# A change to a kernel

A Trainium2 kernel in raw Bass. Each change is traced through the code before it is run; then its result is given, and at the end why.

## The inputs

The reference program's inputs, by name, type and shape:

~~~text
x: float32 [2, 2048, 512]
ctx_1024: float32 [2, 128, 512]
mask_Bx1x1xS2_ik0: int32 [2, 1, 1, 128]
L0_xattn_W_out: float32 [512, 512]
L0_ffn_proj_w: float32 [6, 512]
L0_ffn_anchors: float32 [6, 6]
L0_ffn_routing_temp: float32 []
L0_ffn_w1: float32 [6, 512, 256]
L0_ffn_w2: float32 [6, 256, 512]
~~~

## The kernel

This version passes the check below. Parts that the changes do not touch are left out, as marked.

~~~python
from contextlib import ExitStack
import concourse.bass as bass
from concourse import mybir
ALU = mybir.AluOpType
ACT = mybir.ActivationFunctionType
AX = mybir.AxisListType
F32 = mybir.dt.float32
F32R = mybir.dt.float32r
U32 = mybir.dt.uint32
I32 = mybir.dt.int32
P = 128
HEADS, HD = 16, 32
EXPERTS, HID = 6, 256
LN_EPS = 1e-5
QUANT_TEMP = 0.3
MASKED = 1e20
def xattn_moe(nc, x, ctx_in, mask, w_out, proj_w, anchors, routing_temp, w1, w2, out):
    batches, seq, emb = x.shape
    keys = ctx_in.shape[1]
    kchunks = emb // P
    hpg = P // HD
    blk = 4 * P
    nblk = batches * seq // blk
    ntile = nblk * 4
    blk_per_batch = seq // blk
    scale = float(emb) ** -0.5
# ... lines 27 to 56 left out
    with ctx:
        ctx.enter_context(nc.allow_non_contiguous_dma(reason="one mask value to a partition"))
        base = -(-nc.sbuf_base // 64) * 64
        cursor = [base]
        def size_of(shape):
            n = 4
            for s in shape[1:]:
                n *= s
            return -(-n // 64) * 64
# ... lines 66 to 69 left out
        ident = sb("ident", [P, P])
# ... lines 71 to 75 left out
        earlier = sb("earlier", [P, P])
# ... lines 77 to 98 left out
        xin = sb("xin", [P, 4, emb])
        qT2 = sb("qT2", [P, kchunks, blk])
        xn = sb("xn", [P, 2, emb])
        w2L_base = cursor[0]
        kfT = sb("kfT", [P, batches, kchunks, P])
# ... lines 104 to 106 left out
        selT = sb("selT", [P, batches, kchunks, P], F32R)
# ... lines 108 to 119 left out
        qT, prob = [qT0, qT1, qT2], [prob0, prob1]
        less = sb("less", [P, blk])
        nmax = sb("nmax", [P, 2, 4, HEADS])
        st1 = sb("st1", [P, 4, 6])
        mv1 = sb("mv1", [P, 4, 2])
        vare1 = sb("vare1", [P, 4, 1])
        rstd1 = sb("rstd1", [P, 4, 1])
        mrs1 = sb("mrs1", [P, 4, 1])
        nmr1 = sb("nmr1", [P, 4, 1])
        att_end = cursor[0]
        atL = sb("atL", [P, 2, kchunks, blk], F32R)
        x2_base = cursor[0]
# ... lines 132 to 137 left out
        woH = sb("woH", [P, kchunks, emb], F32R)
        woL = sb("woL", [P, kchunks, emb], F32R)
# ... lines 140 to 166 left out
        spare = cursor[0]
        maski = sb("maski", [P, batches, 1], I32)
        m01 = sb("m01", [P, batches, 1])
        bias = sb("bias", [P, batches, 1])
# ... lines 171 to 173 left out
        un01 = sb("un01", [P, batches, 1])
        pickk = sb("pickk", [P, batches, 1])
        pjraw = sb("pjraw", [EXPERTS, emb])
        cursor[0] = att_end
        kmask = sb("kmask", [P, batches, emb])
# ... lines 179 to 184 stand in the diff
        w1L = sb("w1L", [P, EXPERTS, kchunks, HID], F32R)
        w2L = sb("w2L", [P, EXPERTS, halves, emb], F32R)
        w1H = sb("w1H", [P, EXPERTS, kchunks, HID], F32R)
        w2H = sb("w2H", [P, EXPERTS, halves, emb], F32R)
        cursor[0] = spare
# ... lines 190 to 210 left out
        assert cursor[0] <= nc.sbuf_usable_end
        cursor[0] = att_end
# ... lines 213 to 217 left out
        assert cursor[0] <= x2_base
        cursor[0] = x2_base
        x2t = sb("x2t", [P, RX, emb])
        assert cursor[0] <= mid_base
        cursor[0] = mid_base
        xg = sb("xg", [P, 4, emb])
        ysb = sb("ysb", [P, 2, emb])
        assert cursor[0] <= turned_base
        cursor[0] = turned_base
        yg = sb("yg", [P, RY, 2, emb])
        assert cursor[0] <= exp_end
# ... lines 229 to 236 stand in the diff
        def out_bank(n, t):
            return I_OUT if n < INSIDE else B_OUT + t
        def t2_bank(n):
# ... lines 240 to 243 left out
        B_X, B_UP, B_H, B_Y = 0, 2, 4, 6
        def sem(name):
            return ctx.enter_context(nc.semaphore(name))
        def sems(name, n):
            return [sem(f"{name}{k}") for k in range(n)]
        s_key, s_load = sem("s_key"), sem("s_load")
        s_ident, s_const, s_row1 = sem("s_ident"), sem("s_const"), sem("s_row1")
        s_set, s_gap = sem("s_set"), sem("s_gap")
        s_kmask, s_cnt, s_pickb, s_pickd, s_kfill, s_selk = (
            sem("s_kmask"), sem("s_cnt"), sem("s_pickb"), sem("s_pickd"), sem("s_kfill"), sem("s_selk"))
        s_ktr, s_kT, s_kftr, s_kfT, s_seltr, s_selT = (
            sem("s_ktr"), sem("s_kT"), sem("s_kftr"), sem("s_kfT"), sem("s_seltr"), sem("s_selT"))
        s_woT, s_woH, s_woL = sem("s_woT"), sem("s_woH"), sem("s_woL")
        s_pjT, s_pj = sem("s_pjT"), sem("s_pj")
        s_pool, s_dve = sem("s_pool"), sem("s_dve")
        x_in = sems("x_in", 4)
        st_done, mv_done = sem("st_done"), sem("mv_done")
        rstd_done, xn_done = sem("rstd_done"), sem("xn_done")
        xt1_ready, qT_done = sem("xt1_ready"), sem("qT_done")
        mx_ready, mx_done = sem("mx_ready"), sem("mx_done")
        nmh_done, nml_done = sem("nmh_done"), sem("nml_done")
        mt_ready, mt_done = sem("mt_ready"), sem("mt_done")
        sc_ready, exp_done = sem("sc_ready"), sem("exp_done")
        pv_done, sums_ready, den_done, rec_done, newton_done, less_done, raw_done, at_done = (
            sem("pv_done"), sem("sums_ready"), sem("den_done"), sem("rec_done"), sem("newton_done"), sem("less_done"),
            sem("raw_done"), sem("at_done"))
        xr_in, atH_done, atL_done = sems("xr_in", 4), sem("atH_done"), sem("atL_done")
        out_ready, add_done = sem("out_ready"), sem("add_done")
        st2_done, mv2_done, rs2_done, xn2_done = sem("st2_done"), sem("mv2_done"), sem("rs2_done"), sem("xn2_done")
        nmr2_done, zp_ready, zp_done = sem("nmr2_done"), sem("zp_ready"), sem("zp_done")
        t2_ready, t2_done = sem("t2_ready"), sem("t2_done")
        x2_out = sems("x2_out", 2)
        th = sem("th")
        z_ready, q_done, rt, qa_done, ldif_done, lexp_done, wsel_done, slot_done, w_done = (
            sem("z_ready"), sem("q_done"), sem("rt"), sem("qa_done"), sem("ldif_done"), sem("lexp_done"), sem("wsel_done"),
            sem("slot_done"), sem("w_done"))
        sel_done, pl, pl_ready, used_done, place_done, share_done, scattered = (
            sem("sel_done"), sem("pl"), sem("pl_ready"), sem("used_done"), sem("place_done"), sem("share_done"),
            [sems(f"scattered{p}_", 4) for p in range(2)])
        s_zero, pad_zero, s_pos, tb, pad_ready, tab_done = sem("s_zero"), sem("pad_zero"), sem("s_pos"), sem("tb"), sem("pad_ready"), sem("tab_done")
        wr_in, wH_done, wL_done = sems("wr_in", 2 * EXPERTS), sem("wH_done"), sem("wL_done")
        xg_in = sems("xg_in", 4)
        xt_ready, xh_done, xl_done = sem("xt_ready"), sem("xh_done"), sem("xl_done")
        up_ready, gel_done, ht_ready, hh_done, hl_done = (
            sem("up_ready"), sem("gel_done"), sem("ht_ready"), sem("hh_done"), sem("hl_done"))
        y_ready, yc_done, ya_done, y_out = sem("y_ready"), sem("yc_done"), sem("ya_done"), sems("y_out", 2)
        lst_done, lst_turned, yrow_done = sem("lst_done"), sem("lst_turned"), sem("yrow_done")
        yg_in, x2t_in, o_out = sems("yg_in", RY), sems("x2t_in", RD), sems("o_out", RD)
        half_done, cmb_done = sem("half_done"), sem("cmb_done")
        block = ctx.enter_context(nc.Block())
        def after(eng, semaphore, count):
            if not isinstance(count, int) or count > 0:
                eng.wait_ge(semaphore, count)
        def apart(eng, tick):
            eng.sem_inc(tick, 1)
        def live(v, n):
            return not isinstance(v, int) or 0 <= v < n
        L_LOAD, L_STAT, L_XN, L_XT, L_TOK, L_MT, L_KEY, L_PV, L_DIV = -3, -1, 0, 1, 5, 9, 10, 11, 12
# ... lines 302 to 313 stand in the diff
            for s in range(L_LOAD, S_LAST + 1):
                body(s)
        def quarter(s):
            return (s - L_MID) // 4, (s - L_MID) % 4
        def rows_turned(s):
            w = s - L_MID - 4 - L_T2
            return w, 1 if s < S_LAST else 2
        S_END = L_KEY + ntile
# ... lines 322 to 345 left out
        assert TABLE + 4 < TPI * (T1 // TPI) and L_DN + ONE_Y > TABLE + 4
# ... lines 347 to 356 left out
            s = TILES_OF[0] + 9 + c
            return s if s < SLOTS and TILES_OF[c // 4] < tiles else None
# ... lines 359 to 365 stand in the diff
            for b in range(batches):
                sp.dma_start(maski[:, b, :], mask[b, 0, :, :].rearrange("a k -> k a")).then_inc(s_key, 16)
            def setup():
                sp.dma_start(woraw[:], w_out.rearrange("(c p) d -> p c d", p=P)).then_inc(s_load, 16)
                sp.dma_start(pjraw[:], proj_w).then_inc(s_load, 16)
                sp.dma_start(anc[:], anchors.partition_broadcast(P)).then_inc(s_load, 16)
                sp.dma_start(temp[:], routing_temp.partition_broadcast(P)).then_inc(s_load, 16)
# ... lines 373 to 394 left out
            def attention(s):
                if s == L_KEY + 4 * (nblk - 2):
                    sp.wait_ge(xn_done, ntile)
                    sp.wait_ge(xt1_ready, ntile)
                    sp.wait_ge(sc_ready, hpg * 4 * (nblk - 2))
                    for e in range(EXPERTS):
                        load_w1(e)
                if s == L_KEY + 4 * (nblk - 1):
                    sp.wait_ge(mx_ready, ntile)
                    sp.wait_ge(sc_ready, hpg * 4 * (nblk - 1))
                    sp.wait_ge(mt_ready, nblk)
                    for e in range(4):
                        load_w2(e)
                if s == S_END:
                    sp.wait_ge(sc_ready, hpg * ntile)
                    for e in range(4, EXPERTS):
                        load_w2(e)
                w = s - L_LOAD
                if live(w, ntile):
                    n, t = w // 4, w % 4
                    after(sp, xn_done, w - 3)
                    sp.dma_start(xin[:, t, :], x_t[n, t, :, :]).then_inc(x_in[t], 16)
                if s == 0:
                    setup()
                if s == L_ROWS:
                    sp.wait_ge(at_done, 1)
                w = s - L_ROWS
                if live(w, ntile):
                    load_row(w // 4, w % 4)
                w = s - L_MID
                if live(w, ntile):
                    store_rows(w // 4, w % 4)
                if s == S_LAST:
                    for w in range(S_LAST + 1 - L_ROWS, ntile):
                        load_row(w // 4, w % 4)
# ... lines 430 to 494 left out
        def _(pool):
            nc.gpsimd.memset(ident[:], 0.0).then_inc(s_ident, 1)
            pool.wait_ge(s_ident, 1)
            nc.gpsimd.affine_select(out=ident[:], in_=ident[:], compare_op=ALU.not_equal, fill=1.0, base=0,
# ... lines 499 to 505 left out
            nc.gpsimd.memset(selk[:], 0.0).then_inc(s_row1, 1)
            nc.gpsimd.memset(nmhl[:], 0.0).then_inc(s_row1, 1)
            pool.wait_ge(s_row1, 2)
            for g in range(kchunks):
                rows_g = selk[:, :, g, :].rearrange("p b (h r) -> p b h r", h=hpg)[:, :, :, 2 * g:2 * g + 2]
                nc.gpsimd.memset(rows_g, 1.0).then_inc(s_row1, 1)
            ones_at = nmhl[:].rearrange("p n t (h r) -> p (n t h) r", h=hpg)[:, :, R_BIAS:R_BIAS + 2]
            nc.gpsimd.memset(ones_at, 1.0).then_inc(s_row1, 1)
# ... lines 514 to 520 stand in the diff
                    pool.wait_ge(s_gap, 3)
                    for c in range(kchunks):
# ... lines 523 to 535 stand in the diff
                    nc.gpsimd.iota(rank01[:], pattern=[[1, 2]], base=0, channel_multiplier=0,
                                   allow_small_or_imprecise_dtypes=True).then_inc(s_pos, 1)
                    nc.gpsimd.iota(used[:, 0, :], pattern=[[region, EXPERTS]], base=0, channel_multiplier=0,
                                   allow_small_or_imprecise_dtypes=True).then_inc(s_pos, 1)
                    nc.gpsimd.memset(nextexp[:], 1.0).then_inc(s_pos, 1)
                    pool.wait_ge(s_pos, 8)
                    wraps = nextexp[:].rearrange("p (c e) -> p c e", e=EXPERTS)[:, :, 0:1]
                    nc.gpsimd.memset(wraps, 1.0 - EXPERTS).then_inc(s_pos, 1)
                    pool.wait_ge(s_pos, 9)
                    nc.gpsimd.memset(nextexp[:, 0:1], 0.0).then_inc(s_pos, 1)
            def row_factors(n):
                if live(n, nblk):
# ... lines 548 to 550 left out
                    nc.gpsimd.tensor_scalar(vare2[:], mv2[:, :, 1:2], LN_EPS, None, ALU.add).then_inc(rs2_done, 1)
# ... lines 552 to 565 left out
            def attention(s):
# ... lines 567 to 648 left out
        def _(act):
            nc.scalar.preload_act_table_set("natural_log_exp_and_others")
            for b in range(batches):
# ... lines 652 to 670 stand in the diff
                    nc.scalar.activation(projT[:, :, 0:EXPERTS],
                                         ps[:, B_WT, 0:kchunks * EXPERTS].rearrange("p (k e) -> p k e", k=kchunks),
                                         ACT.Copy).then_inc(s_pj, 1)
            def normalise(n, t):
                if live(n, nblk):
                    act.wait_ge(nmr2_done, n + 1)
                    act.wait_ge(x2_out[n % 2], 64 * (n // 2 + 1))
                    nc.scalar.activation(x2[:, n % 4, t, :], x2[:, n % 4, t, :], ACT.Identity, bias=nmr2[:, t, :],
                                         scale=rstd2[:, t, :]).then_inc(xn2_done, 1)
            def rows_out(n, t):
                if live(n, nblk):
                    act.wait_ge(t2_ready, 4 * n + t + 1)
                    after(act, zp_ready, n)
                    nc.scalar.activation(x2T[:, t, :, :],
                                         ps[:, t2_bank(n), :].rearrange("p (k t) -> p k t", k=kchunks), ACT.Copy)\
                      .then_inc(t2_done, 1)
            def upper(z, e):
                wH, wL = (w1H, w1L) if z == 0 else (w2H, w2L)
                act.wait_ge(wr_in[EXPERTS * z + e], 16)
                act.wait_ge(sc_ready, hpg * ntile)
# ... lines 691 to 696 left out
                nc.scalar.activation(wH[:, e, :, :], wL[:, e, :, :].bitcast(F32), ACT.Copy).then_inc(wH_done, 1)
            def logits_part(n):
                if live(n, nblk):
                    act.wait_ge(zp_ready, n + 1)
                    after(act, z_ready, n)
                    nc.scalar.activation(zpart[:], ps[:, z_bank(n), :], ACT.Copy).then_inc(zp_done, 1)
            def squash(n):
                if live(n, nblk):
                    act.wait_ge(z_ready, n + 1)
                    after(act, qa_done, n)
                    nc.scalar.activation(qr[:], ps[:, z_bank(n), 0:4 * 6].rearrange("p (t d) -> p t d", t=4), ACT.Exp if n + 2 < INSIDE else ACT.Tanh,
                                         scale=(2.0 if n + 2 < INSIDE else 1.0) / QUANT_TEMP).then_inc(q_done, 1)
            def exponentials(n):
                if live(n, nblk):
# ... lines 711 to 716 stand in the diff
                if live(u, ntile):
                    n, g = unit(u)
                    act.wait_ge(at_done, u + 1)
                    after(act, out_ready, 4 * (n - 1))
                    nc.scalar.activation(atH[:, n % 2, g, :], atT[:, u % 2, :], ACT.Copy).then_inc(atH_done, 1)
                v = s - L_KEY
                if live(v, ntile):
                    for h in range(hpg):
# ... lines 725 to 737 stand in the diff
                        rows_out(w // 4, w % 4)
                if (s - L_MT) % kchunks == 0 and live((s - L_MT) // kchunks, nblk):
                    n = (s - L_MT) // kchunks
                    act.wait_ge(mt_ready, n + 1)
                    after(act, sc_ready, hpg * kchunks * (n - 1))
                    nc.scalar.activation(mT[:, n % 2, :], ps[:, B_MT, :], ACT.Copy).then_inc(mt_done, 1)
                d = s - L_PV
                if live(d, ntile):
# ... lines 746 to 749 left out
                    nc.scalar.activation(rden[:, d % 2, :], rden[:, d % 2, :], ACT.Exp, scale=-1.0).then_inc(rec_done, 1)
# ... lines 751 to 754 left out
                if q == 2:
                    squash(i - 2)
# ... lines 757 to 770 stand in the diff
                if q == 1:
                    logits_part(i - 2)
                if q == 3:
# ... lines 774 to 780 stand in the diff
            for e in UPPER_LAST:
                upper(*e)
            def experts(i):
                for k in range(TPI):
# ... lines 785 to 793 left out
                    if live(w, tiles):
                        act.wait_ge(xt_ready, w + 1)
                        after(act, up_ready, w - 1)
                        nc.scalar.activation(xgH[:, p, :, :], ps[:, B_X + p, :].rearrange("p (k t) -> p k t", k=kchunks),
                                             ACT.Copy).then_inc(xh_done, 1)
# ... lines 799 to 804 left out
                    if live(w, tiles):
                        act.wait_ge(ht_ready, w + 1)
                        after(act, y_ready, w - 1)
                        nc.scalar.activation(hH[:, p, :, :], ps[:, B_H + p, 0:HID].rearrange("p (j t) -> p j t", j=halves),
                                             ACT.Copy).then_inc(hh_done, 1)
                    w, p, n = tl(i, k, L_DN)
                    if live(w, tiles) and w >= BY_ACT:
                        act.wait_ge(y_ready, w + 1)
                        after(act, y_out[p], 16 * n)
                        nc.scalar.activation(ysb[:, p, :], ps[:, y_bank(w, p), :], ACT.Copy).then_inc(ya_done, 1)
# ... lines 815 to 819 left out
        def _(dve):
            dve.wait_ge(s_key, 16 * (1 + batches))
            chain = [0]
            def link(ins):
# ... lines 824 to 829 stand in the diff
            link(nc.vector.tensor_scalar(bias[:], m01[:], -1.0, MASKED, ALU.add, ALU.mult))
            link(nc.vector.tensor_scalar(un01[:], m01[:], -1.0, 1.0, ALU.mult, ALU.add))
            dve.wait_ge(s_cnt, 1)
            link(nc.vector.scalar_tensor_tensor(pickk[:], ps[:, B_CNT, 0:batches].unsqueeze(2), 0.0, m01[:],
                                                ALU.is_equal, ALU.mult))
            link(nc.vector.scalar_tensor_tensor(eff[:], ps[:, B_CNT, batches:2 * batches].unsqueeze(2), 0.0, bias[:],
# ... lines 836 to 841 stand in the diff
            for b in range(batches):
                rows_b = selk[:, b, :, :].rearrange("p g (h r) -> p (g h) r", h=hpg)
                nc.vector.tensor_copy(rows_b[:, :, R_BIAS:R_BIAS + 1], bhi[:, b, :].unsqueeze(1).to_broadcast([P, HEADS, 1]))\
# ... lines 845 to 866 stand in the diff
            def maxima(v, heads):
                n, g = unit(v)
                dve.wait_ge(mx_ready, v + 1)
# ... lines 870 to 876 stand in the diff
                def link(ins, k):
                    ins.then_inc(th, 1)
                    dve.wait_ge(th, 3 * n + k)
                link(nc.vector.tensor_scalar(qr[:], qr[:], 1.0, None, ALU.add), 1)
                link(nc.vector.reciprocal(qr[:], qr[:]), 2)
                link(nc.vector.tensor_scalar(qr[:], qr[:], -2.0, 1.0, ALU.mult, ALU.add), 3)
# ... lines 883 to 885 left out
            def router_logits(n):
# ... lines 887 to 899 left out
                nc.vector.tensor_tensor(ldif[:], lgs[:], lmax[:].unsqueeze(2).to_broadcast([P, 4, EXPERTS]),
                                        ALU.subtract).then_inc(ldif_done, 1)
# ... lines 902 to 928 left out
            def shares_rows(n):
# ... lines 930 to 937 left out
                nc.vector.tensor_reduce(place[:, 4 * n:4 * n + 4, :], pslot[:].rearrange("p k t e -> p t k e"),
                                        axis=AX.X, op=ALU.add).then_inc(slot_done, 1)
# ... lines 940 to 942 left out
            def shares_gates(n):
# ... lines 944 to 952 left out
                nc.vector.tensor_reduce(share[:, 4 * n:4 * n + 4, :], pwgt[:].rearrange("p k t e -> p t k e"),
                                        axis=AX.X, op=ALU.add).then_inc(share_done, 1)
# ... lines 955 to 1030 left out
            def rows_to_tiles():
# ... lines 1032 to 1041 left out
                tabled(nc.vector.tensor_tensor(change[:, 1:n], flat[:, 1:n], flat[:, 0:n - 1], ALU.subtract))
            def rows_of_tokens(n):
                if live(n, nblk):
# ... lines 1045 to 1049 left out
                    tabled(nc.vector.tensor_reduce(moved[:], within[:], axis=AX.X, op=ALU.add))
                    nc.vector.tensor_tensor(y_row[:, 4 * n:4 * n + 4, :].rearrange("p t k -> p (t k)"), mine, moved[:], ALU.add)                      .then_inc(yrow_done, 1)
# ... lines 1052 to 1054 left out
                nc.vector.tensor_copy(tab_col[0:1, L_DN + at:L_DN + at + n], ps[0:1, bank, P:P + n]).then_inc(tab_done, 1)
            def lower(z, e):
                wH, wL = (w1H, w1L) if z == 0 else (w2H, w2L)
# ... lines 1058 to 1079 stand in the diff
                    choices(i - 2)
                if live(v, ntile):
                    maxima(v, TOKEN_ORDER)
                if q == 0 and live(i - 3, nblk):
                    shares_rows(i - 3)
                if q == 1 and live(i - 3, nblk):
# ... lines 1086 to 1091 stand in the diff
                    after(dve, less_done, d - 1)
                    nc.vector.tensor_tensor(newton[:, d % 2, :], ps[:, B_DEN, :], rden[:, d % 2, :], ALU.mult)\
                      .then_inc(newton_done, 1)
# ... lines 1095 to 1106 left out
                if s == S_LAST:
                    shares(i - 2)
                if (i, q) == (blk_per_batch + 2, 3):
# ... lines 1110 to 1116 stand in the diff
                if t == 3:
                    moments(INSIDE)
                for e in LOWER_LAST[t]:
                    lower(*e)
            def put_together(c):
# ... lines 1122 to 1124 left out
                nc.vector.scalar_tensor_tensor(x, yg[:, c % RY, 0, :], share[:, c, 0:1], x, ALU.mult, ALU.add).then_inc(half_done, 1)
                dve.wait_ge(half_done, c + 1)
                nc.vector.scalar_tensor_tensor(x, yg[:, c % RY, 1, :], share[:, c, 1:2], x, ALU.mult, ALU.add).then_inc(cmb_done, 1)
            def experts(i):
                for k in range(TPI):
# ... lines 1130 to 1133 left out
                    if live(w, tiles):
                        dve.wait_ge(xh_done, w + 1)
                        nc.vector.tensor_tensor(xgL[:, p, :, :], ps[:, B_X + p, :].rearrange("p (k t) -> p k t", k=kchunks),
                                                xgH[:, p, :, :], ALU.subtract).then_inc(xl_done, 1)
                    w, p, n = tl(i, k, L_HT)
                    if live(w, tiles):
                        dve.wait_ge(hh_done, w + 1)
                        nc.vector.tensor_tensor(hL[:, p, :, :], ps[:, B_H + p, 0:HID].rearrange("p (j t) -> p j t", j=halves),
                                                hH[:, p, :, :], ALU.subtract).then_inc(hl_done, 1)
# ... lines 1143 to 1172 left out
        def _(pe):
            mm = nc.tensor.matmul
# ... lines 1175 to 1177 left out
            mm(ps[:, B_CNT, 0:batches], earlier[:], m01[:].rearrange("p b z -> p (b z)"), start=True, stop=True)
            mm(ps[:, B_CNT, batches:2 * batches], allones[:], m01[:].rearrange("p b z -> p (b z)"), start=True, stop=True)\
                .then_inc(s_cnt, 1)
            for b in range(batches):
                pe.wait_ge(s_kmask, b + 1)
                for g in range(kchunks):
                    last = nc.tensor.transpose(ps[:, B_KT + b, g * P:(g + 1) * P], kmask[:, b, g * P:(g + 1) * P], ident[:])
                last.then_inc(s_ktr, 1)
# ... lines 1186 to 1197 stand in the diff
                    for g in range(kchunks):
# ... lines 1199 to 1240 stand in the diff
                n, g = unit(v)
                b = batch_of(n)
                after(pe, exp_done, hpg * v)
                i, q = quarter(v + L_KEY - 1)
                if q == 1 and live(i - 2, nblk):
                    pe.wait_ge(zp_done, i - 1)
                if q == 2 and live(i - 2, nblk):
# ... lines 1248 to 1253 stand in the diff
                pe.wait_ge(mt_done, n + 1)
                for h in range(hpg):
                    r = h * HD
                    mm(ps[:, B_SC + h, :], kT[r:r + HD, b, g, :], qT[n % 3][r:r + HD, g, :], start=True, stop=False)
                for h in range(hpg):
                    r = h * HD
                    mm(ps[:, B_SC + h, :], selT[r:r + R_BIAS + 2, b, g, :], mT[r:r + R_BIAS + 2, n % 2, :], start=False, stop=True)\
                        .then_inc(sc_ready, 1)
            def project(n, t):
                if live(n, nblk):
# ... lines 1264 to 1268 left out
                    elif t == 0:
                        pe.wait_ge(exp_done, hpg * ntile)
                        pe.wait_ge(qT_done, ntile)
# ... lines 1272 to 1276 left out
                    for g in range(kchunks):
                        mm(o, h[:, g, :], woH[:, g, :], start=(g == 0), stop=False)
                        mm(o, h[:, g, :], woL[:, g, :], start=False, stop=False)
                        last = mm(o, l[:, g, :], woH[:, g, :], start=False, stop=(g == kchunks - 1))
                    last.then_inc(out_ready, 1)
            def rows_transposed(n, t):
                if live(n, nblk):
# ... lines 1284 to 1289 left out
                    for c in range(kchunks):
                        last = nc.tensor.transpose(ps[:, t2_bank(n), c * P:(c + 1) * P], x2[:, n % 4, t, c * P:(c + 1) * P],
                                                   ident[:])
                    last.then_inc(t2_ready, 1)
            def logits_part(n):
                if live(n, nblk):
# ... lines 1296 to 1300 left out
                    for c in range(kchunks):
                        last = mm(ps[c * HD:(c + 1) * HD, z_bank(n), :], projT[:, c, :], x2T[:, :, c, :], start=True, stop=True)
                    last.then_inc(zp_ready, 1)
            def logits(n):
                if live(n, nblk):
                    pe.wait_ge(zp_done, n + 1)
                    after(pe, used_done, n)
                    for t in range(4):
                        last = mm(ps[:, z_bank(n), t * EXPERTS:(t + 1) * EXPERTS], zpart[:, t * P:(t + 1) * P], fold[:],
                                  start=True, stop=True)
                    last.then_inc(z_ready, 1)
            def prefix(n):
                if live(n, nblk):
# ... lines 1314 to 1319 left out
                    for t in range(4):
                        last = mm(ps[:, b, PL0 + (t + 1) * EXPERTS:PL0 + 5 * EXPERTS].rearrange("p (t e) -> p t e", e=EXPERTS),
                                  allones[:].bitcast(F32R), sel[:, t:t + 1, :].bitcast(F32R).to_broadcast([P, 4 - t, EXPERTS]), start=False, stop=(t == 3))
                    last.then_inc(pl_ready, 1)
            def turn_list(bank, count):
                pe.wait_ge(lst_done, count)
                for z in range(2):
                    last = nc.tensor.transpose(ps[0:1, bank, z * P:(z + 1) * P], lst[:, z:z + 1], ident[:])
                last.then_inc(lst_turned, 1)
            def attention(s):
                k = s - L_KEY
                def unit_left(heads):
                    if live(k, ntile):
                        pe.wait_ge(exp_done, hpg * k + heads)
                if live(k, ntile):
                    scores_by_key(k)
                a = s - L_TOK
                if live(a, ntile):
                    scores_by_token(a)
                w = s - L_XT
                if live(w, ntile):
# ... lines 1341 to 1349 stand in the diff
                    unit_left(I_T2 + 1)
                    rows_transposed(w // 4, w % 4)
                if (s - L_MT) % kchunks == 0 and live((s - L_MT) // kchunks, nblk):
                    n = (s - L_MT) // kchunks
                    pe.wait_ge(nml_done, n + 1)
                    unit_left(B_MT + 1)
                    for t in range(4):
                        last = nc.tensor.transpose(ps[:, B_MT, t * P:(t + 1) * P], nmhl[:, n % 2, t, :], ident[:])
                    last.then_inc(mt_ready, 1)
                v = s - L_PV
                if live(v, ntile):
                    pe.wait_ge(exp_done, hpg * (v + 1))
                    if live(a, ntile):
                        pe.wait_ge(mx_done, hpg * a + TOKEN_ORDER.index(B_DEN - B_MX) + 1)
                    after(pe, newton_done, v)
                    for h in range(hpg):
                        last = mm(ps[h * HD:(h + 1) * HD, B_DEN, :], ones[:], prob[v % 2][:, h, :], start=True, stop=True)
                    last.then_inc(sums_ready, 1)
# ... lines 1368 to 1375 left out
                if i >= 0:
                    unit_left(I_OUT + 1)
# ... lines 1378 to 1381 left out
                if live(v, ntile):
                    b, g = batch_of(unit(v)[0]), unit(v)[1]
                    if live(a, ntile):
                        pe.wait_ge(mx_done, hpg * a + TOKEN_ORDER.index(B_NUM - B_MX) + 1)
                    after(pe, raw_done, v)
                    for h in range(hpg):
                        c = g * P + h * HD
                        last = mm(ps[h * HD:(h + 1) * HD, B_NUM, :], ctok[:, b, c:c + HD], prob[v % 2][:, h, :],
                                  start=True, stop=True)
                    last.then_inc(pv_done, 1)
# ... lines 1392 to 1398 stand in the diff
            pe.wait_ge(mx_done, hpg * ntile)
            pe.wait_ge(tab_done, 2)
# ... lines 1401 to 1404 left out
            def experts(i):
# ... lines 1406 to 1409 left out
                for k in range(TPI):
# ... lines 1411 to 1419 left out
                    if live(w, tiles):
# ... lines 1421 to 1423 left out
                        for c in range(kchunks):
                            last = nc.tensor.transpose(ps[:, B_X + p, c * P:(c + 1) * P], xg[:, r, c * P:(c + 1) * P], ident[:])
                        last.then_inc(xt_ready, 1)
# ... lines 1427 to 1430 left out
                    if live(w, tiles):
# ... lines 1432 to 1435 left out
                        for c in range(kchunks):
# ... lines 1437 to 1439 left out
                            last = mm(o, xgH[:, p, c, :], w1l[:, cols], start=False, stop=(c == kchunks - 1))
                        last.then_inc(up_ready, 1)
                    w, p, n = tl(i, k, L_HT)
                    if live(w, tiles):
                        pe.wait_ge(gel_done, w + 1)
                        after(pe, hl_done, w - 1)
                        for c in range(halves):
                            last = nc.tensor.transpose(ps[:, B_H + p, c * P:(c + 1) * P], gel[:, p, c * P:(c + 1) * P], ident[:])
                        last.then_inc(ht_ready, 1)
                    w, p, n = tl(i, k, L_DN)
                    if live(w, tiles):
# ... lines 1451 to 1459 left out
                        for c in range(halves):
# ... lines 1461 to 1463 left out
                            last = mm(o, hH[:, p, c, :], w2l[:, cols], start=False, stop=(c == halves - 1))
# ... lines 1465 to 1489 left out
~~~

## The check

Each version is built for the chip and then run in the instruction-level simulator with its race detector on. The run must end, and the outputs must be finite and agree with the reference within bounds. A version can fail by a data race, a semaphore race, a deadlock, NaN or inf, wrong values, a read of memory that it has not written, or a refusal by the build. The simulator fills memory that was never written with NaN and refuses most reads of bytes that still belong to an earlier tile.

## Change 1, to the kernel above

~~~diff
--- before.py
+++ after.py
@@ -179,6 +179,8 @@
         kfill = sb("kfill", [P, batches, emb])
         pickb = sb("pickb", [P, batches, P])
         selk = sb("selk", [P, batches, kchunks, P])
+        assert cursor[0] <= x2_base + size_of([P, 4, emb])
+        cursor[0] = x2_base + 3 * size_of([P, 4, emb])
         woraw = sb("woraw", [P, kchunks, emb])
         assert cursor[0] <= mid_base
         cursor[0] = w1L_base
@@ -229,8 +231,9 @@
         ps = ctx.enter_context(nc.psum_tensor("ps", [P, 8, 512], F32))
         B_SC, B_XT, B_MT, B_MX, B_NUM, B_DEN = 0, 0, 3, 4, 6, 7
         TOKEN_ORDER = (3, 2, 0, 1)
-        B_CNT, B_SEL, B_WT, B_FILL, B_KT = 2, 2, 2, 4, 6
+        B_CNT, B_SEL, B_WT, B_FILL, B_KT = 2, 2, 1, 4, 6
         B_OUT = 0
+        SOON = 5
         INSIDE, I_OUT, I_T2, I_Z = nblk - 1, 2, 1, 3
         B_LATE = 7
         B_LIST = 5
@@ -302,12 +305,16 @@
         L_SPLIT, L_MID = L_DIV + 1, L_DIV + 5
         L_ROWS, L_T2 = L_MID - 2, 1
         S_LAST = L_MID + 4 * INSIDE - 1
-        def token_bank(h):
-            return B_MX + h
+        def token_bank(v, h):
+            return (B_MX if v >= SOON or v % 2 == 0 else B_SC) + h
+        def turned_bank(w):
+            v = w + L_XT - L_TOK
+            return B_XT if v <= 0 or v + 1 >= SOON else token_bank(v - 1, TOKEN_ORDER[0])
         def rows_twice(s):
             return rows_turned(s)[1] == 2
         def unit(v):
             return v // kchunks, v % kchunks
+        assert SOON == L_KEY - L_TOK
         def batch_of(n):
             return n // blk_per_batch
         def attention_loop(body):
@@ -359,7 +366,7 @@
         def puts(s):
             return [c for c in range(ntok) if put_slot(c) == s]
         N_SETUP_LOADS = 4
-        WT0 = 2
+        WT0 = L_KEY
         @block.sync
         def _(sp):
             sp.dma_start(ctok[:], ctx_in.rearrange("b k d -> k b d")).then_inc(s_key, 16)
@@ -514,7 +521,7 @@
             pool.wait_ge(s_const, 1)
             pool.wait_ge(s_row1, 3 + kchunks)
             def setup(s):
-                if s == 1:
+                if s == 4:
                     nc.gpsimd.memset(ones[:], 1.0).then_inc(s_gap, 1)
                     nc.gpsimd.memset(projT[:], 0.0).then_inc(s_gap, 1)
                     nc.gpsimd.memset(fold[:], 0.0).then_inc(s_gap, 1)
@@ -523,13 +530,13 @@
                         nc.gpsimd.affine_select(out=fold[:], in_=fold[:], compare_op=ALU.not_equal, fill=1.0, base=-HD * c,
                                                 pattern=[[-1, EXPERTS]], channel_multiplier=1).then_inc(s_gap, 1)
                         pool.wait_ge(s_gap, 4 + c)
-                if s == 2:
+                if s == 5:
                     nc.gpsimd.memset(tri[:], 0.0).then_inc(s_const, 1)
                     pool.wait_ge(s_const, 2)
                     nc.gpsimd.affine_select(out=tri[:], in_=tri[:], compare_op=ALU.is_ge, fill=1.0, base=0,
                                             pattern=[[-1, EXPERTS], [1, EXPERTS]], channel_multiplier=0).then_inc(s_const, 1)
                     nc.gpsimd.memset(zeros[:], 0.0).then_inc(s_zero, 1)
-                if s == 3:
+                if s == 6:
                     nc.gpsimd.memset(sel[:, 4, :], 0.0).then_inc(s_pos, 1)
                     nc.gpsimd.iota(slotno[:], pattern=[[0, 1]], base=0, channel_multiplier=1,
                                    allow_small_or_imprecise_dtypes=True).then_inc(s_pos, 1)
@@ -652,19 +659,21 @@
                 act.wait_ge(s_ktr, b + 1)
                 nc.scalar.activation(kT[:, b, :, :], ps[:, B_KT + b, :].rearrange("p (g k) -> p g k", g=kchunks), ACT.Copy)\
                   .then_inc(s_kT, 1)
-            for b in range(batches):
-                act.wait_ge(s_kftr, b + 1)
-                nc.scalar.activation(kfT[:, b, :, :], ps[:, B_FILL + b, :].rearrange("p (g k) -> p g k", g=kchunks), ACT.Copy)\
-                  .then_inc(s_kfT, 1)
-            for b in range(batches):
-                act.wait_ge(s_seltr, b + 1)
-                nc.scalar.activation(selT[:, b, :, :], ps[:, B_SEL + b, :].rearrange("p (g k) -> p g k", g=kchunks), ACT.Copy)\
-                  .then_inc(s_selT, 1)
+            def filled_keys():
+                for b in range(batches):
+                    act.wait_ge(s_kftr, b + 1)
+                    nc.scalar.activation(kfT[:, b, :, :], ps[:, B_FILL + b, :].rearrange("p (g k) -> p g k", g=kchunks), ACT.Copy)\
+                      .then_inc(s_kfT, 1)
+            def selectors():
+                for b in range(batches):
+                    act.wait_ge(s_seltr, b + 1)
+                    nc.scalar.activation(selT[:, b, :, :], ps[:, B_SEL + b, :].rearrange("p (g k) -> p g k", g=kchunks), ACT.Copy)\
+                      .then_inc(s_selT, 1)
             def setup(s):
                 c = s - WT0
                 if 0 <= c < kchunks:
                     act.wait_ge(s_woT, c + 1)
-                    nc.scalar.activation(woH[:, c, :], ps[:, B_WT + c % 2, :], ACT.Copy).then_inc(s_woH, 1)
+                    nc.scalar.activation(woH[:, c, :], ps[:, B_WT, :], ACT.Copy).then_inc(s_woH, 1)
                 if c == kchunks:
                     act.wait_ge(s_pjT, 1)
                     act.wait_ge(s_gap, 3)
@@ -711,6 +720,14 @@
                     act.wait_ge(ldif_done, n + 1)
                     after(act, wsel_done, n)
                     nc.scalar.activation(lexp[:], ldif[:], ACT.Exp).then_inc(lexp_done, 1)
+            def rows_normalised(w):
+                if live(w, ntile):
+                    n, t = w // 4, w % 4
+                    act.wait_ge(rstd_done, 4 * w + 4)
+                    act.wait_ge(x_in[t], 16 * (n + 1))
+                    after(act, xt1_ready, w - 1)
+                    nc.scalar.activation(xn[:, w % 2, :], xin[:, t, :], ACT.Identity, bias=nmr1[:, t, :],
+                                         scale=rstd1[:, t, :]).then_inc(xn_done, 1)
             def attention(s):
                 i, q = quarter(s)
                 u = s - L_SPLIT
@@ -725,13 +742,16 @@
                         act.wait_ge(sc_ready, hpg * v + h + 1)
                         after(act, pv_done, v - 1)
                         nc.scalar.activation(prob[v % 2][:, h, :], ps[:, B_SC + h, :], ACT.Exp, scale=scale).then_inc(exp_done, 1)
+                if 0 < s < 4:
+                    rows_normalised(s - L_XN)
                 w = s - L_XT
                 if live(w, ntile):
                     n, t = w // 4, w % 4
                     act.wait_ge(xt1_ready, w + 1)
                     after(act, sc_ready, hpg * kchunks * (n - 2))
                     nc.scalar.activation(qT[n % 3][:, :, t * P:(t + 1) * P],
-                                         ps[:, B_XT, :].rearrange("p (k t) -> p k t", k=kchunks), ACT.Copy).then_inc(qT_done, 1)
+                                         ps[:, turned_bank(w), :].rearrange("p (k t) -> p k t", k=kchunks), ACT.Copy).then_inc(qT_done, 1)
+                setup(s)
                 if q != 1:
                     w = rows_turned(s)[0]
                     if live(w, ntile):
@@ -757,14 +777,12 @@
                 w = s - L_MID - 4
                 if live(w, ntile):
                     normalise(w // 4, w % 4)
-                w = s - L_XN
-                if live(w, ntile):
-                    n, t = w // 4, w % 4
-                    act.wait_ge(rstd_done, 4 * w + 4)
-                    act.wait_ge(x_in[t], 16 * (n + 1))
-                    after(act, xt1_ready, w - 1)
-                    nc.scalar.activation(xn[:, w % 2, :], xin[:, t, :], ACT.Identity, bias=nmr1[:, t, :],
-                                         scale=rstd1[:, t, :]).then_inc(xn_done, 1)
+                if not 0 < s < 4:
+                    rows_normalised(s - L_XN)
+                if s == 3:
+                    filled_keys()
+                if s == L_TOK:
+                    selectors()
                 if rows_twice(s):
                     w = rows_turned(s)[0] + 1
                     rows_out(w // 4, w % 4)
@@ -774,7 +792,6 @@
                     exponentials(i - 2)
                 for e in UPPER_STEP.get(s, ()):
                     upper(*e)
-                setup(s)
             attention_loop(attention)
             for t in range(4):
                 normalise(INSIDE - 1, t)
@@ -824,6 +841,14 @@
                 chain[0] += 1
                 ins.then_inc(s_set, 1)
                 dve.wait_ge(s_set, chain[0])
+            def statistics(w):
+                n, t = w // 4, w % 4
+                dve.wait_ge(x_in[t], 16 * (n + 1))
+                after(dve, mv_done, w - 3)
+                nc.vector.bn_stats(st1[:, t, :], xin[:, t, :]).then_inc(st_done, 1)
+                dve.wait_ge(st_done, w + 1)
+                after(dve, rstd_done, 4 * (w - 3))
+                nc.vector.bn_aggr(mv1[:, t, :], st1[:, t, :]).then_inc(mv_done, 1)
             link(nc.vector.tensor_scalar(m01[:], maski[:], 0.0, None, ALU.not_equal))
             for b in range(batches):
                 nc.vector.tensor_scalar(kmask[:, b, :], ctok[:, b, :], m01[:, b, :], None, ALU.mult).then_inc(s_kmask, 1)
@@ -836,6 +861,8 @@
                                                 ALU.is_gt, ALU.mult))
             for b in range(batches):
                 nc.vector.tensor_scalar(pickb[:, b, :], allones[:], pickk[:, b, :], None, ALU.mult).then_inc(s_pickb, 1)
+            statistics(0)
+            statistics(1)
             link(nc.vector.tensor_copy(bhi[:].bitcast(F32R), eff[:]))
             link(nc.vector.tensor_tensor(blo[:].bitcast(F32R), eff[:], bhi[:], ALU.subtract))
             dve.wait_ge(s_row1, 2 + kchunks)
@@ -845,22 +872,21 @@
                   .then_inc(s_selk, 1)
                 nc.vector.tensor_copy(rows_b[:, :, R_BIAS + 1:R_BIAS + 2], blo[:, b, :].unsqueeze(1).to_broadcast([P, HEADS, 1]))\
                   .then_inc(s_selk, 1)
-            def fill_keys():
-                for b in range(batches):
-                    dve.wait_ge(s_pickd, b + 1)
-                    nc.vector.scalar_tensor_tensor(kfill[:, b, :], ps[:, B_FILL + b, :], un01[:, b, :], kmask[:, b, :],
-                                                   ALU.mult, ALU.add).then_inc(s_kfill, 1)
+            statistics(2)
+            for b in range(batches):
+                dve.wait_ge(s_pickd, b + 1)
+                nc.vector.scalar_tensor_tensor(kfill[:, b, :], ps[:, B_FILL + b, :], un01[:, b, :], kmask[:, b, :],
+                                               ALU.mult, ALU.add).then_inc(s_kfill, 1)
+            statistics(3)
             def setup(s):
-                if s == 0:
-                    fill_keys()
                 if s == WT0 + 2:
                     dve.wait_ge(s_load, 16 * N_SETUP_LOADS)
                     link(nc.vector.tensor_scalar(tclip[:], temp[:], 0.1, None, ALU.max))
                     link(nc.vector.reciprocal(tinv[:], tclip[:]))
-                c = s - WT0 - 1
+                c = s - WT0
                 if 0 <= c < kchunks:
                     dve.wait_ge(s_woH, c + 1)
-                    nc.vector.tensor_tensor(woL[:, c, :], ps[:, B_WT + c % 2, :], woH[:, c, :], ALU.subtract).then_inc(s_woL, 1)
+                    nc.vector.tensor_tensor(woL[:, c, :], ps[:, B_WT, :], woH[:, c, :], ALU.subtract).then_inc(s_woL, 1)
                 if c == kchunks:
                     dve.wait_ge(s_const, 3)
                     link(nc.vector.tensor_scalar(thr[:], tri[:], -1e-37, None, ALU.mult))
@@ -870,7 +896,7 @@
                 after(dve, nml_done, n - 1)
                 for h in heads:
                     nc.vector.tensor_reduce(nmax[:, n % 2, :, g * hpg + h],
-                                            ps[:, token_bank(h), :].rearrange("p (t k) -> p t k", t=4),
+                                            ps[:, token_bank(v, h), :].rearrange("p (t k) -> p t k", t=4),
                                             axis=AX.X, op=ALU.max, negate=True).then_inc(mx_done, 1)
             RT = 7
             def tanh(n):
@@ -1058,22 +1084,18 @@
                 dve.wait_ge(wH_done, EXPERTS * z + e + 1)
                 nc.vector.tensor_tensor(wL[:, e, :, :], wL[:, e, :, :].bitcast(F32), wH[:, e, :, :], ALU.subtract)\
                   .then_inc(wL_done, 1)
-            def attention(s):
-                d = s - L_DIV
+            def raw_product(d):
                 if live(d, ntile):
                     dve.wait_ge(rec_done, d + 1)
                     dve.wait_ge(pv_done, d + 1)
                     after(dve, at_done, d - 1)
                     nc.vector.tensor_tensor(raw[:, d % 2, :], ps[:, B_NUM, :], rden[:, d % 2, :], ALU.mult).then_inc(raw_done, 1)
+            def attention(s):
+                if s >= L_MID + 1:
+                    raw_product(s - L_DIV)
                 w = s - L_STAT
-                if live(w, ntile):
-                    n, t = w // 4, w % 4
-                    dve.wait_ge(x_in[t], 16 * (n + 1))
-                    after(dve, mv_done, w - 3)
-                    nc.vector.bn_stats(st1[:, t, :], xin[:, t, :]).then_inc(st_done, 1)
-                    dve.wait_ge(st_done, w + 1)
-                    after(dve, rstd_done, 4 * (w - 3))
-                    nc.vector.bn_aggr(mv1[:, t, :], st1[:, t, :]).then_inc(mv_done, 1)
+                if live(w, ntile) and w >= 4:
+                    statistics(w)
                 v = s - L_TOK
                 i, q = quarter(s)
                 if q == 3 and live(i - 2, nblk) and i < INSIDE - 1:
@@ -1086,6 +1108,9 @@
                     shares_gates(i - 3)
                 if (i, q) == (blk_per_batch + 2, 0):
                     first_list()
+                setup(s)
+                if s <= L_MID - 1:
+                    raw_product(s - L_PV)
                 d = s - L_PV
                 if live(d, ntile):
                     dve.wait_ge(rec_done, d + 1)
@@ -1110,7 +1135,6 @@
                     keep_list(B_LIST, 0, T1)
                 for e in LOWER_STEP.get(s, ()):
                     lower(*e)
-                setup(s)
             attention_loop(attention)
             for t in range(4):
                 residual(INSIDE, t)
@@ -1186,12 +1210,13 @@
             for b in range(batches):
                 pe.wait_ge(s_pickb, b + 1)
                 mm(ps[:, B_FILL + b, :], pickb[:, b, :], kmask[:, b, :], start=True, stop=True).then_inc(s_pickd, 1)
-            for b in range(batches):
-                pe.wait_ge(s_selk, 2 * (b + 1))
-                pe.wait_ge(s_row1, 2 + kchunks)
-                for g in range(kchunks):
-                    last = nc.tensor.transpose(ps[:, B_SEL + b, g * P:(g + 1) * P], selk[:, b, g, :], ident[:])
-                last.then_inc(s_seltr, 1)
+            def selectors():
+                for b in range(batches):
+                    pe.wait_ge(s_selk, 2 * (b + 1))
+                    pe.wait_ge(s_row1, 2 + kchunks)
+                    for g in range(kchunks):
+                        last = nc.tensor.transpose(ps[:, B_SEL + b, g * P:(g + 1) * P], selk[:, b, g, :], ident[:])
+                    last.then_inc(s_seltr, 1)
             def fill_keys():
                 for b in range(batches):
                     pe.wait_ge(s_kfill, b + 1)
@@ -1199,42 +1224,37 @@
                         last = nc.tensor.transpose(ps[:, B_FILL + b, g * P:(g + 1) * P], kfill[:, b, g * P:(g + 1) * P], ident[:])
                     last.then_inc(s_kftr, 1)
             def setup(s):
-                if s == 0:
-                    fill_keys()
                 c = s - WT0
                 if 0 <= c < kchunks:
                     if c == 0:
                         pe.wait_ge(s_load, 16 * N_SETUP_LOADS)
-                        pe.wait_ge(s_selT, batches)
-                    after(pe, s_woL, c - 1)
+                        pe.wait_ge(s_gap, 1)
                     for r in range(kchunks):
-                        last = nc.tensor.transpose(ps[:, B_WT + c % 2, r * P:(r + 1) * P], woraw[:, r, c * P:(c + 1) * P], ident[:])
+                        last = nc.tensor.transpose(ps[:, B_WT, r * P:(r + 1) * P], woraw[:, r, c * P:(c + 1) * P], ident[:])
                     last.then_inc(s_woT, 1)
                 if c == kchunks:
-                    pe.wait_ge(s_woL, 3)
                     for r in range(kchunks):
                         last = nc.tensor.transpose(ps[:, B_WT, r * EXPERTS:(r + 1) * EXPERTS], pjraw[:, r * P:(r + 1) * P],
                                                    ident[0:EXPERTS, 0:EXPERTS])
                     last.then_inc(s_pjT, 1)
                 if c == kchunks + 1:
-                    pe.wait_ge(s_woL, kchunks)
-                    pe.wait_ge(s_pj, 1)
                     pe.wait_ge(s_const, 3)
                     pe.wait_ge(s_pos, 10)
                     pe.wait_ge(s_gap, 3 + kchunks)
-                    pe.wait_ge(s_kT, batches)
             def scores_by_token(v):
                 n, g = unit(v)
-                pe.wait_ge(qT_done, 4 * n + 4)
+                pe.wait_ge(qT_done, max(4 * n + 4, min(v + L_TOK - L_XT, 4 + SOON - 1)))
+                if v == 1:
+                    pe.wait_ge(s_selT, batches)
                 pe.wait_ge(s_kfT, batches)
                 pe.wait_ge(s_kT, batches)
-                after(pe, mx_done, hpg * v)
+                after(pe, mx_done, hpg * (v if v >= SOON else v - 1))
                 after(pe, newton_done, v + L_TOK - L_PV)
                 after(pe, raw_done, v + L_TOK - L_PV)
                 for t in range(4):
                     for h in range(hpg):
                         r = h * HD
-                        last = mm(ps[:, token_bank(h), t * P:(t + 1) * P], qT[n % 3][r:r + HD, g, t * P:(t + 1) * P],
+                        last = mm(ps[:, token_bank(v, h), t * P:(t + 1) * P], qT[n % 3][r:r + HD, g, t * P:(t + 1) * P],
                                   kfT[r:r + HD, batch_of(n), g, :], start=True, stop=True)
                 last.then_inc(mx_ready, 1)
             def scores_by_key(v):
@@ -1248,6 +1268,11 @@
                     pe.wait_ge(q_done, i - 1)
                 if q == 3 and live(i - 2, nblk):
                     pe.wait_ge(used_done, i - 1)
+                after(pe, s_woL, min(v + L_KEY - WT0, kchunks))
+                if v + L_KEY > WT0 + kchunks:
+                    pe.wait_ge(s_pj, 1)
+                if v == 0:
+                    pe.wait_ge(s_selT, batches)
                 after(pe, t2_done, rows_turned(v + L_KEY)[0])
                 after(pe, add_done, v + L_KEY - L_MID)
                 pe.wait_ge(qT_done, min(v + L_KEY - L_XT, ntile))
@@ -1341,9 +1366,18 @@
                     pe.wait_ge(xn_done, w + 1)
                     after(pe, qT_done, w)
                     unit_left(B_XT + 1)
+                    if 0 < a < SOON:
+                        pe.wait_ge(mx_done, hpg * (a - 1) + 1 + (TOKEN_ORDER.index(B_XT) if a + 1 == SOON else 0))
                     for c in range(kchunks):
-                        last = nc.tensor.transpose(ps[:, B_XT, c * P:(c + 1) * P], xn[:, w % 2, c * P:(c + 1) * P], ident[:])
+                        last = nc.tensor.transpose(ps[:, turned_bank(w), c * P:(c + 1) * P], xn[:, w % 2, c * P:(c + 1) * P], ident[:])
                     last.then_inc(xt1_ready, 1)
+                if 0 <= s - WT0 <= kchunks + 1:
+                    unit_left(B_WT + 1)
+                    setup(s)
+                if s == 3:
+                    fill_keys()
+                if s == 4:
+                    selectors()
                 i, q = quarter(s)
                 w = rows_turned(s)[0]
                 if live(w, ntile):
@@ -1392,7 +1426,6 @@
                 if s == S_LAST - 1:
                     pe.wait_ge(mx_done, hpg * ntile)
                     turn_list(B_LIST, 1)
-                setup(s)
             attention_loop(attention)
             for t in range(4):
                 project(INSIDE, t)
~~~

### Trace

1. Hunks, in order.
- `woraw` moves to `x2_base + 3*size_of([P,4,emb])`; new assert.
- `B_WT` 2→1; `SOON = 5`.
- `token_bank(v,h)`, `turned_bank(w)`: banks 0-7 in steps 5-9.
- `WT0` 2→10.
- Pool setup steps 1,2,3→4,5,6 (`s_gap`, `s_const`, `s_zero`, `s_pos`).
- ACT: `filled_keys` at s=3, `selectors` at s=5, `rows_normalised` early for s=1..3, `setup` after the qT copy.
- DVE: `statistics(0..3)` and `kfill` in the prologue, `woL` from bank 1, `raw_product` early for s≤16, `setup` before it.
- PE: `fill_keys` s=3, `selectors` s=4, `setup` s=10..15, changed waits on `qT_done`, `mx_done`, `s_selT`, `s_woL`, `s_pj`, `s_gap`.

Constants: kchunks=4, hpg=4, emb=512 (one transposed tile fills a bank), L_XT=1, L_TOK=5, L_KEY=10, L_PV=11, L_MID=17. `SOON == 10-5` holds.

2. SBUF. `B_KT + b` from bank 6 allows two batches at most. kmask 4096 + kfill 4096 + pickb 1024 + selk 4096 = 13312 bytes from `att_end`; atL is 16384, so the new assert holds. `woraw` takes bytes 24576..32768 above `x2_base`, slot 3 of `x2[:, n % 4, t, :]`. The declarations of x2 and `mid_base` are left out. PE reads `woraw` up to s=13. Can `load_row(3, 0)` at s=27 overwrite it early? At s=27 SP first loads xin w=30 behind `after(sp, xn_done, 27)`; block index `blk_per_batch + 2` inside the loop gives at least 32 tiles, so w=30 is live. ACT reaches that count only after its s=13 `wait_ge(s_woT, 4)`. The overwrite is ordered.

3. Bank table. Scores by token: a=0 (s=5) banks 4-7, a=1 0-3, a=2 4-7, a=3 0-3, a≥4 4-7. `turned_bank`: w≤4 bank 0, w=5 bank 7, w=6 bank 3, w=7 bank 7, w≥8 bank 0. DVE reads heads in order 3,2,0,1, one `mx_done` each; the Trainium skill (PSUM) states that the VectorE and ScalarE queues are strict FIFO and that an increment on the instruction fires at its completion.

4. Transposes of xn against DVE reads.
- w=5 (a=1) into bank 7: waits `mx_done` 1, head 3 of unit 0, bank 7.
- w=6 (a=2) into bank 3: waits 5, head 3 of unit 1, bank 3.
- w=7 (a=3) into bank 7: waits 9, head 3 of unit 2.
- w=8 (a=4) into bank 0: waits 12+1+2=15; unit 3 gives 13 (bank 3), 14 (bank 2), 15 (bank 0).
Each count names the read of the bank overwritten. `after(pe, qT_done, w)` covers the earlier ACT copies.

5. `scores_by_token`.
- a=0: `s_kfT` frees 4,5; `s_kT` frees 6,7; `qT_done` 4.
- a=1: `qT_done` max(4,5)=5 frees bank 0 (w=4); `s_selT` frees 2,3; bank 1 is unused so far.
- a=2: `qT_done` 6 frees bank 7 (w=5); `mx_done` 4 ends unit 0.
- a=3: `qT_done` 7 frees bank 3; `mx_done` 8 ends unit 1.
- a=4: `qT_done` 8 frees bank 7; `mx_done` 12 ends unit 2.
- a=5: `mx_done` 20 ends unit 4.
All use `start=True, stop=True`, so no accumulation is disturbed.

6. s=9 and 10. The mT transposes write bank 3, read by unit 3 at count 13; PE already waited for 15 in this step. `scores_by_key(0)` writes banks 0-3: `qT_done` 9 frees bank 0, count 15 frees bank 2, `mt_done` 1 frees bank 3. Bank 1 is read at count 16; `scores_by_key(0)` comes after `pe.wait_ge(nml_done, 1)`, the product of block 0's maxima. The producer of `nml_done` is left out; it consumes all 16 heads of `nmax`, the last written at count 16.

7. Prologue banks. PE `selectors` overwrites bank 2 (`B_CNT`) after `s_selk`, incremented after the linked reads `pickk` and `eff`. `fill_keys` overwrites bank 4+b after `s_kfill` b+1, the DVE read of that bank. `selT` is read from s=10 behind `s_selT`. `kfill` reads `kmask` after `s_pickd`, which PE gives after waiting on `s_kmask`.

8. Early cycles? ACT order: rn0; rn1, qT0; rn2, qT1; rn3, qT2, filled_keys; qT3, rn4; qT4, rn5, selectors. PE: XT0, XT1, XT2, fill_keys, XT3, selectors, token 0, XT4, token 1. rn(w) needs `xt1_ready` w-1; XT(w) needs `xn_done` w+1 and `qT_done` w, all earlier in ACT's order. `filled_keys` needs PE's `fill_keys` at s=3, after XT2, and `fill_keys` itself waits only on `s_kfill` from the DVE prologue. `statistics(0..3)` wait on the first four loads, and their `after` counts are ≤0. `statistics(4)` at s=3 needs `x_in[0]` 32, so `xn_done` 1. `w >= 4` prevents a double count of `st_done`. Every wait points backwards.

9. Bank 1 as `B_WT`, s=10..14. PE writes it after `unit_left(2)`, `exp_done` 4k+2, the read of head 1. ACT copies after `s_woT` c+1, DVE subtracts after `s_woH` c+1, so the two reads are serial. `scores_by_key(v)` waits `s_woL` min(v,4): v=1 needs 1 (c=0), v=4 needs 4 (c=3). The pj transposes at s=14 follow that wait; v=5 has 15>14 and waits `s_pj`. These replace the removed waits: `project` and `logits_part` start at s≥17, behind `s_woL` 4 and `s_pj` 1. `I_T2 = 1` is first used at s=22. DVE's `setup(s)` follows `maxima`, and PE's setup depends on nothing later in DVE's step, which rules out a cycle.

10. `pe.wait_ge(s_gap, 1)`. Three memsets increment `s_gap` with no wait between; could the count 1 be ambiguous? PE reaches it at s=10, after `xn_done` 10, which needs `rstd_done` 40. The producer of `rstd_done` is left out; on Pool it would come after `pool.wait_ge(s_gap, 3)` of step 4. Independently, `ones` is the first of the three, and the Trainium skill (TensorE) gives GPSIMD as strict FIFO per core, with each core writing its own partitions of all three tiles in order, so any increment implies `ones` is written. ACT waits `s_gap` 3 at s=14; PE waits `s_const` 3, `s_pos` 10, `s_gap` 7 at s=15, all reached by Pool step 6.

11. `raw_product`. s=11..16 give d=0..5, s=17 gives none, s=18 gives d=6: each d once, in order. It waits `rec_done`, `pv_done` d+1 and `at_done` d-1. PE's pv at step s needs `raw_done` s-11, reached one step earlier (s=17: 6, from d=5), and `mx_done` from `maxima`, ahead in DVE's step. With i<0 the `project` branch is skipped. Lines 1368-1381 and 1095-1106 are partly left out.

12. Weighing. No printed line gives an unordered access, a cycle or a changed value; new operands are DVE and ACT reads of PSUM and PE writes of fp32. The riskiest new access is the w=8 transpose into bank 0 while DVE finishes unit 3, closed by `mx_done` 15 through `TOKEN_ORDER.index(B_XT)`; next is the reuse of bank 1, closed by `after(pe, s_woL, ...)`. The residual risk is a race in lines left out. The version is expected to pass.

Verdict before the run: it passes the check (chance of passing: 82 in 100).

### Result

The version passed the check. It also gave the right result on a Trainium2 chip.

## Why change 1 passed

A near version failed with a data race:

~~~text
PsumBankConflict: PSUM bank conflict (core 0): DVE READ(ps) and the earlier PE WRITE(ps) both use PSUM bank 4, partitions 0-31, and nothing orders them: the earlier instruction is PE instruction #49 and engine DVE is only synchronized with PE instructions through #44.
Prior Instruction I-6798 :  PE Matmult out=[dt.float32@ps_set+2432:[[4096, 128], [1, 128]]] in=[dt.float32@kfT_77_set:[[1024, 32], [1, 128]], dt.float32@qT0_78_set+384:[[2048, 32], [1, 128]]] start_tensor_calc=True stop_tensor_calc=True tile_size=(32, 128) tile_position=(0, 0) 
[cut]
~~~

From that version to this one (the hunks that bear on the fault; 5 others are left out):

~~~diff
--- before.py
+++ after.py
@@ -305,10 +306,14 @@
         L_ROWS, L_T2 = L_MID - 2, 1
         S_LAST = L_MID + 4 * INSIDE - 1
-        def token_bank(h):
-            return B_MX + h
+        def token_bank(v, h):
+            return (B_MX if v >= SOON or v % 2 == 0 else B_SC) + h
+        def turned_bank(w):
+            v = w + L_XT - L_TOK
+            return B_XT if v <= 0 or v + 1 >= SOON else token_bank(v - 1, TOKEN_ORDER[0])
         def rows_twice(s):
             return rows_turned(s)[1] == 2
         def unit(v):
             return v // kchunks, v % kchunks
+        assert SOON == L_KEY - L_TOK
         def batch_of(n):
             return n // blk_per_batch
@@ -889,17 +893,9 @@
             def maxima(v, heads):
                 n, g = unit(v)
+                dve.wait_ge(mx_ready, v + 1)
                 after(dve, nml_done, n - 1)
-                if v < SOON:
-                    for k in range(2):
-                        dve.wait_ge(mx_ready if k else mx_half, v + 1)
-                        nc.vector.tensor_reduce(nmax[:, n % 2, 2 * k:2 * k + 2, g * hpg:(g + 1) * hpg].rearrange("p t h -> p h t"),
-                                                ps[:, B_MX:B_MX + hpg, 2 * k * P:2 * (k + 1) * P]
-                                                .rearrange("p h (t k) -> p h t k", t=2),
-                                                axis=AX.X, op=ALU.max, negate=True).then_inc(mx_done, hpg // 2)
-                    return
-                dve.wait_ge(mx_ready, v + 1)
                 for h in heads:
                     nc.vector.tensor_reduce(nmax[:, n % 2, :, g * hpg + h],
-                                            ps[:, token_bank(h), :].rearrange("p (t k) -> p t k", t=4),
+                                            ps[:, token_bank(v, h), :].rearrange("p (t k) -> p t k", t=4),
                                             axis=AX.X, op=ALU.max, negate=True).then_inc(mx_done, 1)
             RT = 7
@@ -1248,20 +1244,17 @@
             def scores_by_token(v):
                 n, g = unit(v)
-                pe.wait_ge(qT_done, 4 * n + 4)
+                pe.wait_ge(qT_done, max(4 * n + 4, min(v + L_TOK - L_XT, 4 + SOON - 1)))
+                if v == 1:
+                    pe.wait_ge(s_selT, batches)
                 pe.wait_ge(s_kfT, batches)
                 pe.wait_ge(s_kT, batches)
-                if v >= SOON:
-                    after(pe, mx_done, hpg * v)
+                after(pe, mx_done, hpg * (v if v >= SOON else v - 1))
                 after(pe, newton_done, v + L_TOK - L_PV)
                 after(pe, raw_done, v + L_TOK - L_PV)
                 for t in range(4):
-                    if v < SOON and t % 2 == 0:
-                        after(pe, mx_done, hpg * v - (hpg // 2 if t == 0 else 0))
                     for h in range(hpg):
                         r = h * HD
-                        last = mm(ps[:, token_bank(h), t * P:(t + 1) * P], qT[n % 3][r:r + HD, g, t * P:(t + 1) * P],
+                        last = mm(ps[:, token_bank(v, h), t * P:(t + 1) * P], qT[n % 3][r:r + HD, g, t * P:(t + 1) * P],
                                   kfT[r:r + HD, batch_of(n), g, :], start=True, stop=True)
-                    if v < SOON and t == 1:
-                        last.then_inc(mx_half, 1)
                 last.then_inc(mx_ready, 1)
             def scores_by_key(v):
@@ -1374,6 +1367,8 @@
                     after(pe, qT_done, w)
                     unit_left(B_XT + 1)
+                    if 0 < a < SOON:
+                        pe.wait_ge(mx_done, hpg * (a - 1) + 1 + (TOKEN_ORDER.index(B_XT) if a + 1 == SOON else 0))
                     for c in range(kchunks):
-                        last = nc.tensor.transpose(ps[:, B_XT, c * P:(c + 1) * P], xn[:, w % 2, c * P:(c + 1) * P], ident[:])
+                        last = nc.tensor.transpose(ps[:, turned_bank(w), c * P:(c + 1) * P], xn[:, w % 2, c * P:(c + 1) * P], ident[:])
                     last.then_inc(xt1_ready, 1)
                 if 0 <= s - WT0 <= kchunks + 1:
~~~

For units 1 to 4 the change lets PE score unit v while DVE still reduces unit v-1: `after(pe, mx_done, hpg * (v if v >= SOON else v - 1))`. This is safe because `token_bank(v, h)` alternates banks 4-7 and 0-3 over units 0 to 4, and `maxima` reads only after `dve.wait_ge(mx_ready, v + 1)`, raised by the last of the 16 matmuls. The tightest reuse is the w=8 transpose into bank 0. It waits for `mx_done` 12+1+2=15, the reduce of bank 0 in unit 3.

The near version overlapped inside the banks. DVE waited on `mx_half`, raised at `t == 1`, and read columns 0-255 of banks 4-7 while PE still had t=2 and t=3 to write there. The message's write `ps_set+2432` is 4·512+384: bank 4, t=3, matching `qT0_78_set+384`. Counting from 0, the matmul t=1, h=3 is number 7 of a unit and t=3, h=0 is number 12. The gap of 5 matches #44 and #49.

The rule comes from the message and from the Trainium skill (PSUM — Partial Sum Buffer), which agree: two engines on one bank and quadrant collide even on disjoint columns, so the guard goes by bank, not by address. The near version on a chip: not run.

The trace in hindsight. Steps 3 to 5 decided it: each reused bank was matched to the count of its last read.

Step 11 is false in part: "reached one step earlier" holds up to s=17. From s=18, `raw_done` s-11 comes from d=s-12 at the head of the same DVE step (s=18: count 7, d=6). That product waits on `pv_done` 7 and `rec_done` 7, both from s=17, and on `at_done` 5, whose producer is left out; the printed waits form no cycle.

Step 2 (x2, `mid_base`, the target of `load_row`), step 6 (the producer of `nml_done`) and step 10 (the producer of `rstd_done`, the shapes of `ones`, `projT`, `fold`) rested on left-out lines. The pass settles these doubts for the check.

To carry over. When a change overlaps matmul writes with DVE or ACT reads of PSUM, tabulate the bank of every access per step and check that no read can run beside an unordered write to the same bank and quadrant; splitting a bank by columns does not separate them.
